# A change to a kernel

A Trainium2 kernel in raw Bass. Each change is traced through the code before it is run; then its result is given, and at the end why.

## The inputs

The reference program's inputs, by name, type and shape:

~~~text
x: float32 [12500, 32]
src: int32 [200000]
dst: int32 [200000]
edge_attr_3: float32 [200000, 3]
edge_attr_5: float32 [200000, 5]
edge_type_86: int32 [200000]
edge_weight1: float32 [200000, 1]
L0_gnn_W: float32 [6, 8, 8]
L1_gnn_weight: float32 [16, 32, 32]
L1_gnn_w_comp: float32 [86, 16]
L1_gnn_self_loop_weight: float32 [32, 32]
L1_gnn_A1_w: float32 [32, 32]
L1_gnn_A1_b: float32 [32]
L1_gnn_A2_w: float32 [32, 32]
L1_gnn_A2_b: float32 [32]
L1_gnn_rel_emb: float32 [86, 32]
~~~

## The kernel

This version passes the check below. Parts that the changes do not touch are left out, as marked.

~~~python
import concourse.bass as bass
from concourse import mybir
from contextlib import ExitStack
import numpy as np
F32 = mybir.dt.float32
I32 = mybir.dt.int32
I16 = mybir.dt.int16
U8 = mybir.dt.uint8
BF16 = mybir.dt.bfloat16
ALU = mybir.AluOpType
ACT = mybir.ActivationFunctionType
AX_X = mybir.AxisListType.X
N, F = 12500, 32
E = 200000
NREL, NBASE = 86, 16
P = 128
M = -(-N // P)
NPAD = M * P
NWIN = NPAD + P
J = 12
GE = P * J
FULL = E // GE
JT = -(-(E - FULL * GE) // P)
NG = FULL + 1
T = FULL * J + JT
EPAD = T * P
WN = 16
JH = J // 2
HW = JH * WN
NCH = 7
MC = M // NCH
MQ = P // F
MU = 3 * MQ
NU = -(-M // MU)
KA = F + 1
KT = KA + NBASE
C0, C1 = 9, 17
PASSES = -(-N // WN)
QS = [[0, 3, 5, 7, 9], [0, 5, 9, 13, 17]]
CQ = [3, 5]
NOWHERE = NWIN + 1
EPS = 1e-5
SUMS0, CENTRED0, SUMS1 = (slice(a * F, (a + 1) * F) for a in range(3))
OUT = [slice(0, 2 * F), SUMS1]
assert NOWHERE < 1 << 15 and NREL <= 1 << 8
assert NCH * MC == M and FULL % 2 == 0 and JT <= JH
def gathers_of_pass(q):
    return len(range(q, NG, 4)) * J - (J - JT if q == FULL % 4 else 0)
class Group:
    def __init__(self, i, r, k):
        self.i, self.r, self.k = i, r, k
        self.b = r % 2
        self.q = r % 4
        self.s = i * 4 + r
        self.tail = isinstance(self.s, int) and self.s == FULL
        self.nj = JT if self.tail else J
    def order(self):
        return self.k * NG + self.s + 1
    def order2(self):
        return self.k * len(range(self.b, NG, 2)) + self.i * 2 + self.r // 2 + 1
    def order4(self):
        return self.k * len(range(self.q, NG, 4)) + self.i + self.r // 4 + 1
    def halves(self):
        return -(-self.nj // JH), min(self.nj, JH) * WN
    def gathers(self):
        if self.tail:
            return gathers_of_pass(self.q)
        return self.i * J + (self.r // 4 + 1) * J
def unit(u):
    return slice(u * MU, min((u + 1) * MU, M))
def wait(eng, sem, n):
    if not isinstance(n, int) or n > 0:
        eng.wait_ge(sem, n)
def over_steps(eng, k, body, lag):
    def step(i, r):
        body([Group(i, r - d, k) if not isinstance(i, int) or 0 <= i * 4 + r - d < NG else None for d in range(lag + 1)])
    for t in range(4):
        step(0, t)
    with eng.Fori(0, FULL // 4 - 1) as i:
        for u in range(4):
            step(i, 4 + u)
    for t in range(FULL // 4 * 4, NG + lag):
        step(0, t)
def all_steps(body, lag):
    for s in range(NG + lag):
        body([Group(0, s - d, 0) if 0 <= s - d < NG else None for d in range(lag + 1)])
def build(nc, x, src_t, dst_t, dnext_t, dst, etype, edge, tile_first, tile_last, group_first, group_last, group_of_tile,
          place_first, ramp, cg, w0, w1, a1b, a2, a2b, relT, wcomp, out):
    h_table = [nc.dram_tensor(f"h_table{n}", (NPAD, F), F32).ap() for n in range(2)]
    dst_short = nc.dram_tensor("dst_short", (EPAD,), I16).ap()
    typ_short = nc.dram_tensor("typ_short", (EPAD,), U8).ap()
    p_table = nc.dram_tensor("p_table", (NWIN, 3 * KA), BF16).ap()
    with ExitStack() as ctx:
        def sb(name, shape, dt=F32):
            return ctx.enter_context(nc.sbuf_tensor(name, shape, dt))
        def sem(name):
            return ctx.enter_context(nc.semaphore(name))
        ps = ctx.enter_context(nc.psum_tensor("ps", [P, 8, 512], F32))
        G_ps = ps[:, 0:2, :]
        ex_ps = ps[:, 2:4, :]
        oT_ps = ps[0:2 * F, 4, :]
        o_ps = ps[0:HW, 5, 0:4 * F].rearrange("p (h o) -> p h o", h=2)
        win_ps = ps[0:3 * F, 6, 0:P]
        agg_ps = [ps[:, b, 0:MC * F].rearrange("p (m f) -> p m f", f=F) for b in range(2)]
        hT_ps = [ps[:, 2 + b, 0:MU // MQ * P] for b in range(2)]
        p_ps = [ps[:, 4 + b, 0:MU * KA] for b in range(2)]
        ramp_sb = sb("ramp_sb", [P, P + 2])
        iota_row, iota_col, node_in_tile = ramp_sb[:, 0:P], ramp_sb[:, P:P + 1], ramp_sb[0:HW, P + 1:P + 2]
        ident = sb("ident", [P, P])
        zero = sb("zero", [P, 3 * KA], BF16)
        eps = sb("eps", [P, 1])
        cg_sb = sb("cg_sb", [P, CQ[0], F])
        w0_sb = sb("w0_sb", [P, CQ[0], F])
        w0c = sb("w0c", [P, CQ[0], 2 * F])
        w0_sum = sb("w0_sum", [P, CQ[0]])
        w1_sb = sb("w1_sb", [P, CQ[1], F])
        a1b_sb = sb("a1b_sb", [F, KA])
        a2_sb = sb("a2_sb", [F, F])
        a2b_sb = sb("a2b_sb", [F, 1])
        relT_sb = sb("relT_sb", [F, NREL])
        relb_sb = sb("relb_sb", [F, NREL])
        p_w4 = sb("p_w4", [P, MQ * KA])
        rel_tab = sb("rel_tab", [NREL, KT])
        rel_left = sb("rel_left", [NREL, KT])
        rel_3 = sb("rel_3", [NREL, 3, KT], BF16)
        X = sb("X", [P, M, F])
        H = sb("H", [P, M, F])
        squares = sb("squares", [P, 2, MC, F])
        row_sum = sb("row_sum", [P, M])
        row_var = sb("row_var", [P, M])
        row_std = sb("row_std", [P, M])
        row_rstd = sb("row_rstd", [P, M])
        hT = sb("hT", [P, 2, MU // MQ * P])
        p_left = sb("p_left", [P, M, KA])
        h0 = p_left[:].rearrange("p m k -> p (m k)")[:, 0:M * F].rearrange("p (m f) -> p m f", f=F)
        h_rows = [h0, H[:]]
        aggT = sb("aggT", [3 * F, NWIN])
        bases = sb("bases", [1, 2, NG], I32)
        node_all = sb("node_all", [P, 2, NG])
        rel_all = sb("rel_all", [P, T])
        rel_group = sb("rel_group", [P, T])
        last_all = sb("last_all", [P, T])
        place = sb("place", [HW, NG, 2])
        span_max = sb("span_max", [1, 2])
        too_wide = sb("too_wide", [1, 2])
        beyond = sb("beyond", [1, 1], I32)
        idx = sb("idx", [P, T], I32)
        coef0 = sb("coef0", [P, 2, J, C0])
        dst_b = sb("dst_b", [P, 2, GE], I16)
        typ_b = sb("typ_b", [NREL, 2, GE], U8)
        p_win = sb("p_win", [P, 2, 3, KA], BF16)
        xg = sb("xg", [P, 4, J, F])
        S = sb("S", [P, 2, J, WN])
        dstT = sb("dstT", [P, J, P], BF16)
        typT = sb("typT", [NREL, J, P], BF16)
        prod = sb("prod", [P, J, F])
        dots = sb("dots", [P, J])
        score = sb("score", [P, J])
        score_r = sb("score_r", [P, J])
        att = sb("att", [P, J])
        coef1 = sb("coef1", [P, 2, J, C1])
        Z = sb("Z", [P, 2, J, C1 * WN])
        R = sb("R", [HW, 2, 2, P])
        G_sb = sb("G_sb", [P, CQ[1], 2, HW])
        oT_sb = sb("oT_sb", [2 * F, 2, HW])
        o_sb = sb("o_sb", [HW, 2, 2 * F])
        room = Z[:].rearrange("p b j z -> p (b j z)").bitcast(I32)
        dst_all, dnext_all, first_all, group_all = (room[:, i * T:(i + 1) * T] for i in range(4))
        scratch = sb("scratch", [P, 5 * NG + 2 * T], I32)
        base_all, place_all = scratch[:, 0:NG], scratch[0:HW, NG:3 * NG].rearrange("p (g h) -> p g h", h=2)
        group_row = [scratch[0:1, (3 + i) * NG:(4 + i) * NG] for i in range(2)]
        tile_row = [scratch[0:1, 5 * NG + i * T:5 * NG + (i + 1) * T] for i in range(2)]
# ... lines 173 to 185 left out
        span_set, span_max_set, wide_set, beyond_set = sem("span_set"), sem("span_max_set"), sem("wide_set"), sem("beyond_set")
        windows_set, place_set = sem("windows_set"), sem("place_set")
        pw_ps_ready, pw_set = sem("pw_ps_ready"), sem("pw_set")
        sum_set, centred_set, squares_set, var_set = sem("sum_set"), sem("centred_set"), sem("squares_set"), sem("var_set")
# ... lines 190 to 199 left out
        class Edge:
            def __init__(self, n):
                self.coef_in = [sem(f"coef_in{n}_{b}") for b in range(2)]
                self.rows_in = [sem(f"rows_in{n}_{b}") for b in range(2)]
                self.pwin_in = [sem(f"pwin_in{n}_{b}") for b in range(2)]
                self.gathered = [sem(f"gathered{n}_{q}") for q in range(4)]
# ... lines 206 to 233 left out
        block = ctx.enter_context(nc.Block())
        def all_passes(eng, passes, restart=None, finish=None):
            passes(0)
            eng.wait_ge(beyond_set, 1)
            too_far = eng.value_load(beyond[0:1, 0:1], min_val=0, max_val=1)
            with eng.If(too_far):
                if restart:
                    restart()
                with eng.Fori(1, PASSES + 1) as k:
                    passes(k)
                if finish:
                    finish()
        @block.sync
        def _(sp):
# ... lines 248 to 266 left out
            def store_h(n, c):
                table = h_table[n].rearrange("(p m) f -> p m f", m=M)
                sp.wait_ge(h_set, n * NCH + c + 1)
                sp.dma_start(table[:, c * MC:(c + 1) * MC, :], h_rows[n][:, c * MC:(c + 1) * MC, :])\
                  .then_inc(h_stored[n], 16)
            def store_p(u):
                table = p_table[0:NPAD, :].rearrange("(p m) k -> p m k", m=M)
                sp.wait_ge(p_set, u + 1)
                sp.dma_start(table[:, unit(u), :], p_rows[:, unit(u)].rearrange("p m a k -> p m (a k)")).then_inc(p_stored, 16)
            def edge_loads(n):
                L = layers[n]
                def tiles(g):
                    return slice(FULL * J, T) if g.tail else bass.ds(g.s * J, J)
                def pass_started(g):
                    if isinstance(g.s, int) and g.s < 2 and not isinstance(g.k, int):
                        sp.wait_ge(L.added, g.k * NG)
                        sp.nop().then_inc(L.load_go, 1)
                        sp.wait_ge(L.moved_on, g.k * 3)
                        sp.nop().then_inc(L.load_go, 1)
                def load_coefs(g):
                    wait(sp, L.Z_set, g.order() * 2 - 4)
                    sp.nop().then_inc(L.load_go, 1)
                    sp.dma_start(coef0[:, g.b, 0:g.nj, :], edge[:, tiles(g), :]).then_inc(L.coef_in[g.b], 16)
                def load_rows(g):
                    b, ne = g.b, g.nj * P
                    edges = slice(FULL * GE, EPAD) if g.tail else bass.ds(g.s * GE, GE)
                    wait(sp, L.typT_set, g.order() - 2)
                    sp.nop().then_inc(L.load_go, 1)
                    sp.dma_start(dst_b[:, b, 0:ne], dst_short[edges].partition_broadcast(P)).then_inc(L.rows_in[b], 16)
                    sp.dma_start(typ_b[:, b, 0:ne], typ_short[edges].partition_broadcast(NREL)).then_inc(L.rows_in[b], 16)
                def load_pwin(g):
                    base = sp.value_load(bases[0:1, n, bass.ds(g.s, 1)], min_val=0, max_val=NPAD)
                    wait(sp, L.ex_done, g.order() - 2)
                    sp.nop().then_inc(L.load_go, 1)
                    sp.dma_start(p_win[:, g.b].rearrange("p a k -> p (a k)"), p_table[bass.ds(base, P), :])\
                      .then_inc(L.pwin_in[g.b], 16)
                def early(g, groups):
                    return isinstance(g.s, int) and isinstance(g.k, int) and g.s < groups
                def loads(g):
                    pass_started(g)
                    if n == 0:
                        load_coefs(g)
                    else:
                        if not early(g, 2):
                            load_rows(g)
                        load_pwin(g)
# ... lines 313 to 342 left out
        def _(pool):
            def edge_gathers(n):
                L = layers[n]
                def gather(g):
                    wait(pool, L.summed, g.order() - 4)
                    pool.nop().then_inc(L.gather_go, 1)
                    for t in range(g.s * J, g.s * J + g.nj):
                        pool.indirect_dma_start(
                            xg[:, g.q, t - g.s * J, :], None, h_table[n],
                            bass.IndirectOffsetOnAxis(ap=idx[:, t:t + 1], axis=0)).then_inc(L.gathered[g.q], 16)
                def one_pass(k):
                    if not isinstance(k, int):
                        pool.wait_ge(L.added, k * NG)
                        pool.nop().then_inc(L.gather_go, 1)
                        pool.inc_swdge_sem(L.gathered, [16 * gathers_of_pass(q) for q in range(4)], mode="sub")
                        pool.nop().then_inc(L.recounted, 1)
                    for s in range(NG):
                        gather(Group(0, s, k))
# ... lines 361 to 367 left out
        def _(pe):
            def turn_agg(rows, c, used, count, done):
                wait(pe, used, count)
                for m in range(MC):
                    at = c * MC + m
                    last = pe.transpose(agg_ps[c % 2][:, m, :], aggT[rows, at:at + M * (P - 1) + 1:M], ident[rows, rows])
                last.then_inc(done, 1)
            def node_tables(u):
                if u < NU:
                    pe.wait_ge(h_set, NCH + -(-unit(u).stop // MC))
                    wait(pe, hT_set, u - 1)
                    for m in range(0, unit(u).stop - u * MU, MQ):
                        four = H[:, u * MU + m:min(u * MU + m + MQ, M), :].rearrange("p m f -> p (m f)")
                        last = pe.transpose(hT_ps[u % 2][0:four.shape[1], m * F:m * F + P], four, ident[:])
                    last.then_inc(h_turned, 1)
                if u >= 1:
                    v = u - 1
                    pe.wait_ge(hT_set, v + 1)
                    wait(pe, p_high_set, v - 1)
                    for m in range(0, unit(v).stop - v * MU, MQ):
                        k = min(MQ, M - v * MU - m)
                        last = pe.matmul(p_ps[v % 2][:, m * KA:(m + k) * KA], hT[0:k * F, v % 2, m * F:m * F + P],
                                         p_w4[0:k * F, 0:k * KA], start=True, stop=True)
                    last.then_inc(p_mm, 1)
            def edge_sums(n):
                L = layers[n]
                qs, cq = QS[n], CQ[n]
                no = OUT[n].stop - OUT[n].start
                weights = w0c if n == 0 else w1_sb
                def attention_rows(g):
                    pe.wait_ge(L.typT_set, g.order())
                    pe.wait_ge(L.pwin_in[g.b], g.order2() * 16)
                    wait(pe, L.coef_set, g.order() - 1)
                    for j in range(g.nj):
                        to = ex_ps[:, j // JH, j % JH * KT:j % JH * KT + KT]
                        for a in range(3):
                            pe.matmul(to, typT[:, j, :], rel_3[:, a, :], start=(a == 0), stop=False)
                        for a in range(3):
                            last = pe.matmul(to[:, 0:KA], dstT[:, j, :], p_win[:, g.b, a, :], start=False, stop=(a == 2))
                    last.then_inc(L.ex_done, 1)
                def project(g):
                    hh, w = g.halves()
                    pe.wait_ge(L.G_set, g.order())
                    wait(pe, L.oT_set, g.order() - 1)
                    for c in range(cq):
                        rows = P if c < cq - 1 else F
                        last = pe.matmul(oT_ps[0:no, 0:hh * w], weights[0:rows, c, :], G_sb[0:rows, c, 0:hh, 0:w],
                                         start=(c == 0), stop=(c == cq - 1))
                    last.then_inc(L.projected, 1)
                def turn(g):
                    hh, w = g.halves()
                    pe.wait_ge(L.oT_set, g.order())
                    wait(pe, L.o_set, g.order() - 1)
                    pe.nop().then_inc(L.turn_go, 1)
                    for h in range(hh):
                        last = pe.transpose(o_ps[0:w, h, 0:no], oT_sb[0:no, h, 0:w], ident[0:no, 0:no])
                    last.then_inc(L.turned, 1)
                def place_rows(g):
                    hh, w = g.halves()
                    pe.wait_ge(L.o_set, g.order())
                    pe.wait_ge(L.R_set, g.order())
                    wait(pe, L.added, g.order() - 1)
                    pe.nop().then_inc(L.turn_go, 1)
                    for h in range(hh):
                        last = pe.matmul(win_ps[OUT[n]], o_sb[0:w, h, 0:no], R[0:w, g.b, h, :], start=(h == 0),
                                         stop=(h == hh - 1), tile_position=(0, OUT[n].start))
                    last.then_inc(L.placed, 1)
                def sum_edges(g, back):
                    wait(pe, L.G_set, g.order() - 1)
                    pe.wait_ge(L.gathered[g.q], g.gathers() * 16)
                    pe.wait_ge(L.Z_set, g.order() * 2 - 1)
                    for j in range(g.nj):
                        if j == JH:
                            pe.wait_ge(L.Z_set, g.order() * 2)
                        bank = G_ps[:, j // JH, 0:cq * HW].rearrange("p (c j n) -> p c j n", c=cq, j=JH)
                        for q in range(4):
                            last = pe.matmul(bank[q * F:(q + 1) * F, 0:qs[q + 1] - qs[q], j % JH, :], xg[:, g.q, j, :],
                                             Z[:, g.b, j, qs[q] * WN:qs[q + 1] * WN], start=True, stop=True,
                                             tile_position=(0, q * F))
                        if j == g.nj - 1:
                            last.then_inc(L.summed, 1)
                        if back and j == min(g.nj, J // 3) - 1:
                            turn(back)
                        if back and j == min(g.nj, 2 * J // 3) - 1:
                            place_rows(back)
                def step(gs):
                    if n == 1 and gs[0]:
                        attention_rows(gs[0])
                    if gs[2]:
                        project(gs[2])
                    if gs[1]:
                        sum_edges(gs[1], gs[2])
                    elif gs[2]:
                        turn(gs[2])
                        place_rows(gs[2])
                def one_pass(k):
                    if not isinstance(k, int):
                        pe.wait_ge(L.recounted, k)
                        over_steps(pe, k, step, 2)
                    else:
                        all_steps(step, 2)
# ... lines 469 to 471 left out
            for q in range(MQ):
                pe.matmul(ps[q * F:(q + 1) * F, 6, 0:KA], a2_sb[:], a1b_sb[:], start=True, stop=True, tile_position=(0, q * F))
            pe.matmul(ps[0:NREL, 7, 0:KA], relb_sb[:], a1b_sb[:], start=True, stop=True).then_inc(pw_ps_ready, 1)
            pe.wait_ge(ident_set, 1)
            pe.wait_ge(w0_set, 3)
# ... lines 477 to 494 left out
        def _(act):
            def node_rows(n, c):
                if c < NCH:
                    act.wait_ge(agg_used if n else centred_set, c + 1)
                    if c >= 2:
                        act.wait_ge(var_set, n * NCH + c - 1)
                    act.activation(squares[:, c % 2], H[:, c * MC:(c + 1) * MC, :], ACT.Square).then_inc(squares_set, 1)
                if c >= 1:
                    act.wait_ge(var_set, n * NCH + c)
                    act.activation(row_std[:, (c - 1) * MC:c * MC], row_var[:, (c - 1) * MC:c * MC], ACT.Sqrt,
                                   bias=eps[:, 0:1], scale=1.0 / F).then_inc(std_set, 1)
            def node_tables(u):
                if u < NU:
                    act.wait_ge(h_turned, u + 1)
                    wait(act, p_mm, u - 1)
                    k, n = min(MQ, M - u * MU) * F, -(-(unit(u).stop - u * MU) // MQ) * P
                    act.activation(hT[0:k, u % 2, 0:n], hT_ps[u % 2][0:k, 0:n], ACT.Copy).then_inc(hT_set, 1)
                if u >= 1:
                    v = u - 1
                    act.wait_ge(p_mm, v + 1)
                    rows = p_ps[v % 2][:, 0:(unit(v).stop - v * MU) * KA].rearrange("p (m k) -> p m k", k=KA)
                    act.activation(p_left[:, unit(v), :], rows, ACT.Copy).then_inc(p_full_set, 1)
                    act.activation(p_rows[:, unit(v), 0, :], rows, ACT.Copy).then_inc(p_high_set, 1)
            def edge_copies(n):
                L = layers[n]
                cq = CQ[n]
                no = OUT[n].stop - OUT[n].start
                def attention(g):
                    act.wait_ge(L.score_set, g.order())
                    act.activation(score_r[:, 0:g.nj], score[:, 0:g.nj], ACT.Relu).then_inc(L.score_r_set, 1)
                    act.wait_ge(L.score_r_set, g.order())
                    act.activation(att[:, 0:g.nj], score_r[:, 0:g.nj], ACT.Tanh, scale=float(F) ** -0.5)\
                       .then_inc(L.att_set, 1)
                def copy_G(g):
                    hh, w = g.halves()
                    act.wait_ge(L.summed, g.order())
                    wait(act, L.projected, g.order() - 1)
                    bank = G_ps[:, 0:hh, 0:cq * HW].rearrange("p h (c w) -> p h c w", c=cq)
                    to = G_sb[:, 0:cq, 0:hh, 0:w].rearrange("p c h w -> p h c w")
                    act.activation(to[0:F, :, cq - 1, :], bank[0:F, :, cq - 1, 0:w], ACT.Copy)
                    act.activation(to[:, :, 0:cq - 1, :], bank[:, :, 0:cq - 1, 0:w], ACT.Copy).then_inc(L.G_set, 1)
                def copy_oT(g):
                    hh, w = g.halves()
                    act.wait_ge(L.projected, g.order())
                    wait(act, L.turned, g.order() - 1)
                    act.activation(oT_sb[0:no, 0:hh, 0:w], oT_ps[0:no, 0:hh * w].rearrange("p (h w) -> p h w", h=hh),
                                   ACT.Copy).then_inc(L.oT_set, 1)
                def copy_o(g):
                    hh, w = g.halves()
                    act.wait_ge(L.turned, g.order())
                    wait(act, L.placed, g.order() - 1)
                    act.activation(o_sb[0:w, 0:hh, 0:no], o_ps[0:w, 0:hh, 0:no], ACT.Copy).then_inc(L.o_set, 1)
                def step(gs):
                    if n == 1 and gs[1]:
                        attention(gs[1])
                    if gs[2]:
                        copy_G(gs[2])
                        copy_oT(gs[2])
                        copy_o(gs[2])
# ... lines 554 to 563 left out
            for q in range(MQ):
                at = slice(q * F, (q + 1) * F)
                act.activation(p_w4[at, q * KA:(q + 1) * KA], ps[at, 6, 0:KA], ACT.Copy).then_inc(pw_set, 1)
            act.activation(rel_tab[:, 0:KA], ps[0:NREL, 7, 0:KA], ACT.Copy).then_inc(pw_set, 1)
            act.wait_ge(short_set, 2)
            act.dma_start(dst_short.rearrange("(p t) -> p t", t=T), dst_16).then_inc(short_stored, 16)
# ... lines 570 to 577 left out
        def _(dve):
            def node_rows(n):
                for c in range(NCH + 2):
                    new, mid, old = (slice(a * MC, (a + 1) * MC) for a in (c, c - 1, c - 2))
                    o = n * NCH + c + 1
                    if n == 1 and c < NCH:
                        dve.wait_ge(centred_turned, c + 1)
                        dve.tensor_tensor(H[:, new, :], H[:, new, :], agg_ps[c % 2], ALU.add).then_inc(agg_used, 1)
                    if 1 <= c <= NCH:
                        dve.wait_ge(squares_set, o - 1)
                        dve.tensor_reduce(row_var[:, mid], squares[:, (c - 1) % 2], AX_X, ALU.add).then_inc(var_set, 1)
                    if n == 0 and c < NCH:
                        dve.wait_ge(x_in[c], 16)
                        dve.tensor_reduce(row_sum[:, new], X[:, new, :], AX_X, ALU.add).then_inc(sum_set, 1)
                    if c >= 2:
                        dve.wait_ge(std_set, o - 2)
                        dve.reciprocal(row_rstd[:, old], row_std[:, old]).then_inc(rstd_set, 1)
                    if n == 0 and c < NCH:
                        dve.wait_ge(sum_set, o)
                        dve.scalar_tensor_tensor(out=H[:, new, :], in0=row_sum[:, new].unsqueeze(2).broadcast_to([P, MC, F]),
                                                 scalar=-1.0 / F, in1=X[:, new, :], op0=ALU.mult, op1=ALU.add)\
                           .then_inc(centred_set, 1)
                    if c >= 2:
                        dve.wait_ge(rstd_set, o - 2)
                        dve.wait_ge(squares_set, o - 2)
                        dve.scalar_tensor_tensor(out=h_rows[n][:, old, :], in0=H[:, old, :], scalar=0.0,
                                                 in1=row_rstd[:, old].unsqueeze(2).broadcast_to([P, MC, F]),
                                                 op0=ALU.max, op1=ALU.mult).then_inc(h_set, 1)
            def split_p(c):
                at = unit(c)
                dve.wait_ge(p_high_set, c + 1)
                dve.tensor_tensor(p_left[:, at, :], p_left[:, at, :], p_rows[:, at, 0, :], ALU.subtract).then_inc(p_left_set, 1)
                dve.wait_ge(p_left_set, c + 1)
                dve.tensor_copy(p_rows[:, at, 1, :], p_left[:, at, :]).then_inc(p_mid_set, 1)
                dve.wait_ge(p_mid_set, c + 1)
                dve.tensor_tensor(p_rows[:, at, 2, :], p_left[:, at, :], p_rows[:, at, 1, :], ALU.subtract).then_inc(p_set, 1)
            def edge_work(n):
                L = layers[n]
                C = C0 if n == 0 else C1
                def tiles(v, g):
                    return v[:, FULL * J:T] if g.tail else v[:, bass.ds(g.s * J, J)]
                def one_hots(g):
                    b, nj, o = g.b, g.nj, g.order()
                    wait(dve, L.Z_set, o * 2 - 4)
                    dve.tensor_tensor(S[:, b, 0:nj, :], tiles(rel_all, g).unsqueeze(2).broadcast_to([P, nj, WN]),
                                      iota_row[:, 0:WN].unsqueeze(1).broadcast_to([P, nj, WN]), ALU.is_equal)\
                       .then_inc(L.S_set, 1)
                    if n == 1:
                        dve.tensor_copy(coef1[:, b, 0:nj, NBASE], tiles(last_all, g)).then_inc(L.last_set, 1)
                        dve.wait_ge(L.rows_in[b], g.order2() * 32)
                        wait(dve, L.ex_done, o - 1)
                        node = node_all[:, n, FULL:NG] if g.tail else node_all[:, n, bass.ds(g.s, 1)]
                        dve.tensor_scalar(dstT[:, 0:nj, :].rearrange("p j e -> p (j e)"), dst_b[:, b, 0:nj * P], node, None,
                                          ALU.is_equal).then_inc(L.dstT_set, 1)
                        dve.wait_ge(L.dstT_set, o)
                        dve.tensor_scalar(typT[:, 0:nj, :].rearrange("p j e -> p (j e)"), typ_b[:, b, 0:nj * P],
                                          iota_col[0:NREL], None, ALU.is_equal).then_inc(L.typT_set, 1)
                def banks(v, nj):
                    return v.rearrange("p (h j) f -> p h j f", j=min(nj, JH))
                def ex_rows(nj):
                    return ex_ps[:, 0:-(-nj // JH), 0:min(nj, JH) * KT].rearrange("p h (j k) -> p h j k", k=KT)
                def scores(g):
                    nj, o = g.nj, g.order()
                    rows = ex_rows(nj)
                    dve.wait_ge(L.gathered[g.q], g.gathers() * 16)
                    dve.wait_ge(L.ex_done, o)
                    dve.tensor_tensor(banks(prod[:, 0:nj, :], nj), banks(xg[:, g.q, 0:nj, :], nj), rows[:, :, :, 0:F],
                                      ALU.mult).then_inc(L.prod_set, 1)
                    dve.wait_ge(L.prod_set, o)
                    dve.tensor_reduce(dots[:, 0:nj], prod[:, 0:nj, :], AX_X, ALU.add).then_inc(L.dots_set, 1)
                    dve.wait_ge(L.dots_set, o)
                    two, jj = "p (h j) -> p h j", min(nj, JH)
                    dve.tensor_tensor(score[:, 0:nj].rearrange(two, j=jj), dots[:, 0:nj].rearrange(two, j=jj),
                                      rows[:, :, :, F], ALU.add).then_inc(L.score_set, 1)
                def coefficients(g):
                    nj = g.nj
                    dve.wait_ge(L.att_set, g.order())
                    dve.tensor_tensor(banks(coef1[:, g.b, 0:nj, 0:NBASE], nj), ex_rows(nj)[:, :, :, KA:KT],
                                      banks(att[:, 0:nj].unsqueeze(2).broadcast_to([P, nj, NBASE]), nj),
                                      ALU.mult).then_inc(L.coef_set, 1)
                def spread(g):
                    b, nj, o = g.b, g.nj, g.order()
                    if n == 0:
                        dve.wait_ge(L.coef_in[b], g.order2() * 16)
                        coef = coef0[:, b, 0:nj, :]
                    else:
                        dve.wait_ge(L.coef_set, o)
                        dve.wait_ge(L.last_set, o)
                        coef = coef1[:, b, 0:nj, :]
                    dve.wait_ge(L.S_set, o)
                    wait(dve, L.summed, o - 2)
                    for lo in range(0, nj, JH):
                        js, k = slice(lo, min(lo + JH, nj)), min(JH, nj - lo)
                        dve.tensor_tensor(Z[:, b, js, 0:C * WN].rearrange("p j (c n) -> p j c n", n=WN),
                                          coef[:, js, :].unsqueeze(3).broadcast_to([P, k, C, WN]),
                                          S[:, b, js, :].unsqueeze(2).broadcast_to([P, k, C, WN]),
                                          ALU.mult).then_inc(L.Z_set, 2 if g.tail else 1)
                    hh, w = g.halves()
                    wait(dve, L.placed, o - 2)
                    at = place[0:w, FULL, 0:hh] if g.tail else place[0:w, bass.ds(g.s, 1), :].rearrange("p a h -> p (a h)")
                    dve.tensor_tensor(R[0:w, b, 0:hh, :], at.unsqueeze(2).broadcast_to([w, hh, P]),
                                      iota_row[0:w].unsqueeze(1).broadcast_to([w, hh, P]), ALU.is_equal)\
                       .then_inc(L.R_set, 1)
                def add(g):
                    base = dve.value_load(bases[0:1, n, bass.ds(g.s, 1)], min_val=0, max_val=NPAD)
                    dve.wait_ge(L.placed, g.order())
                    wait(dve, L.added, g.order() - 1)
                    window = aggT[OUT[n], bass.ds(base, P)]
                    dve.tensor_tensor(window, window, win_ps[OUT[n]], ALU.add).then_inc(L.added, 1)
                def step(gs):
                    if n == 1 and gs[1]:
                        scores(gs[1])
                    if gs[0]:
                        one_hots(gs[0])
                    if n == 1 and gs[1]:
                        coefficients(gs[1])
                    if gs[3]:
                        add(gs[3])
                    if gs[1]:
                        spread(gs[1])
                def restart():
                    dve.wait_ge(L.added, NG)
                    dve.memset(aggT[OUT[n], :], 0.0).then_inc(L.restarted, 1)
                    dve.tensor_scalar(rel_all[:], rel_group[:], float(WN), None, ALU.add).then_inc(L.restarted, 1)
                    dve.tensor_scalar(node_all[:, n, :], node_all[:, n, :], float(-WN), None, ALU.add).then_inc(L.restarted, 1)
                    dve.tensor_scalar(bases[:, n, :], bases[:, n, :], float(-WN), None, ALU.add).then_inc(L.restarted, 1)
                    dve.tensor_copy(place[:].rearrange("p g h -> p (g h)"), node_in_tile.broadcast_to([HW, NG * 2]))\
                       .then_inc(L.restarted, 1)
                    dve.wait_ge(L.restarted, 5)
                def one_pass(k):
                    if not isinstance(k, int):
                        dve.wait_ge(L.added, k * NG)
                        dve.tensor_scalar(rel_all[:], rel_all[:], float(-WN), None, ALU.add).then_inc(L.moved_on, 1)
                        dve.tensor_scalar(node_all[:, n, :], node_all[:, n, :], float(WN), None, ALU.add).then_inc(L.moved_on, 1)
                        dve.tensor_scalar(bases[:, n, :], bases[:, n, :], float(WN), float(NPAD), ALU.add, ALU.min)\
                           .then_inc(L.moved_on, 1)
                        dve.wait_ge(L.moved_on, k * 3)
                        dve.wait_ge(L.recounted, k)
                    over_steps(dve, k, step, 3)
                dve.wait_ge(agg_cleared, 1)
                all_passes(dve, one_pass, restart, lambda: dve.wait_ge(L.added, (PASSES + 1) * NG))
                dve.wait_ge(L.added, NG)
                dve.nop().then_inc(sums_done, 1)
            dve.memset(zero[:], 0.0).then_inc(pad_zero, 1)
            dve.memset(eps[:], EPS).then_inc(eps_set, 1)
            dve.memset(p_w4[:], 0.0).then_inc(p_w4_zero, 1)
            node_rows(0)
            dve.wait_ge(consts_in, 16)
            dve.wait_ge(windows_in, 16 * 12)
            dve.tensor_tensor(rel_all[:], dst_all, first_all, ALU.subtract).then_inc(windows_set, 1)
            dve.tensor_tensor(rel_group[:], dst_all, group_all, ALU.subtract).then_inc(windows_set, 1)
            dve.tensor_tensor(last_all[:], dst_all, dnext_all, ALU.not_equal).then_inc(windows_set, 1)
            for n in range(2):
                dve.tensor_tensor(node_all[:, n, :], base_all, iota_col.broadcast_to([P, NG]), ALU.add)\
                   .then_inc(windows_set, 1)
            dve.tensor_tensor(place[:], place_all, base_all[0:HW].unsqueeze(2).broadcast_to([HW, NG, 2]), ALU.subtract)\
               .then_inc(place_set, 1)
            dve.wait_ge(place_set, 1)
            dve.tensor_scalar(place[:], place[:], node_in_tile, None, ALU.add).then_inc(windows_set, 1)
            dve.tensor_tensor(tile_row[1].bitcast(F32), tile_row[1], tile_row[0], ALU.subtract).then_inc(span_set, 1)
            dve.tensor_tensor(span, group_row[1], group_row[0], ALU.subtract).then_inc(span_set, 1)
            dve.wait_ge(span_set, 2)
            dve.tensor_reduce(span_max[:, 0:1], tile_row[1].bitcast(F32), AX_X, ALU.max).then_inc(span_max_set, 1)
            dve.tensor_reduce(span_max[:, 1:2], span, AX_X, ALU.max).then_inc(span_max_set, 1)
            dve.wait_ge(span_max_set, 2)
            dve.tensor_scalar(too_wide[:, 0:1], span_max[:, 0:1], float(WN), None, ALU.is_ge).then_inc(wide_set, 1)
            dve.tensor_scalar(too_wide[:, 1:2], span_max[:, 1:2], float(P), None, ALU.is_ge).then_inc(wide_set, 1)
            dve.wait_ge(wide_set, 2)
            dve.tensor_tensor(beyond[:], too_wide[:, 0:1], too_wide[:, 1:2], ALU.max).then_inc(beyond_set, 1)
            dve.tensor_tensor(ident[:], iota_row, iota_col.broadcast_to([P, P]), ALU.is_equal).then_inc(ident_set, 1)
            dve.wait_ge(weights_in, 128)
            dve.tensor_tensor(w0c[:, :, 0:F], w0_sb[:], cg_sb[:], ALU.mult).then_inc(w0_set, 1)
            dve.wait_ge(w0_set, 1)
            dve.tensor_reduce(w0_sum[:], w0c[:, :, 0:F], AX_X, ALU.add).then_inc(w0_set, 1)
            dve.wait_ge(w0_set, 2)
            dve.scalar_tensor_tensor(out=w0c[:, :, F:2 * F], in0=w0_sum[:].unsqueeze(2).broadcast_to([P, CQ[0], F]),
                                     scalar=-1.0 / F, in1=w0c[:, :, 0:F], op0=ALU.mult, op1=ALU.add).then_inc(w0_set, 1)
            dve.tensor_scalar(relb_sb[:], relT_sb[:], a2b_sb[:, 0:1], None, ALU.add).then_inc(relb_set, 1)
            dve.wait_ge(pw_set, 1 + MQ)
            dve.tensor_copy(rel_3[:, 0, :], rel_tab[:]).then_inc(rel_3_set, 1)
            dve.wait_ge(rel_3_set, 1)
            dve.tensor_tensor(rel_left[:], rel_tab[:], rel_3[:, 0, :], ALU.subtract).then_inc(rel_left_set, 1)
            dve.wait_ge(rel_left_set, 1)
            dve.tensor_copy(rel_3[:, 1, :], rel_left[:]).then_inc(rel_3_set, 1)
            dve.wait_ge(rel_3_set, 2)
            dve.tensor_tensor(rel_3[:, 2, :], rel_left[:], rel_3[:, 1, :], ALU.subtract).then_inc(rel_3_set, 1)
            dve.wait_ge(words_in, 32)
            dve.tensor_copy(dst_16, dst_words).then_inc(short_set, 1)
            dve.tensor_copy(typ_8, typ_words).then_inc(short_set, 1)
            dve.wait_ge(windows_set, 6)
            edge_work(0)
            dve.wait_ge(h_stored[0], 16 * NCH)
            node_rows(1)
            for u in range(NU):
                split_p(u)
            for c in range(NCH):
                dve.wait_ge(agg_turned, c + 1)
                xc = X[:, c * MC:(c + 1) * MC, :]
                dve.tensor_tensor(xc, xc, agg_ps[c % 2], ALU.add).then_inc(x_set, 1)
            edge_work(1)
            for c in range(NCH):
                dve.wait_ge(agg_turned, NCH + c + 1)
                xc = X[:, c * MC:(c + 1) * MC, :]
                dve.scalar_tensor_tensor(out=xc, in0=agg_ps[c % 2], scalar=0.0, in1=xc,
                                         op0=ALU.max, op1=ALU.add).then_inc(out_set, 1)
def _cg_table():
    import math
# ... lines 785 to 798 left out
    def su2(l1, l2, l3):
        c = np.zeros((2 * l1 + 1, 2 * l2 + 1, 2 * l3 + 1), dtype=np.complex128)
        for m1 in range(-l1, l1 + 1):
            for m2 in range(-l2, l2 + 1):
                if -l3 <= m1 + m2 <= l3:
                    c[m1 + l1, m2 + l2, m1 + m2 + l3] = coeff(l1, m1, l2, m2, l3, m1 + m2)
        return c
    def real(l):
        q = np.zeros((2 * l + 1, 2 * l + 1), dtype=np.complex128)
        for m in range(-l, 0):
            q[l + m, l + abs(m)] = 1 / np.sqrt(2)
            q[l + m, l - abs(m)] = -1j / np.sqrt(2)
        q[l, l] = 1.0
        for m in range(1, l + 1):
            q[l + m, l + abs(m)] = (-1) ** m / np.sqrt(2)
            q[l + m, l - abs(m)] = 1j * (-1) ** m / np.sqrt(2)
        return (-1j) ** l * q
# ... lines 816 to 818 left out
    first = {0: 0, 1: 1, 2: 4}
# ... lines 820 to 828 left out
def _quarters(w, layer):
    w = np.asarray(w)
    to = np.zeros((4, F, CQ[layer], F), w.dtype)
    for q in range(4):
        lo, hi = QS[layer][q:q + 2]
        to[q, :, 0:hi - lo] = w[lo:hi].transpose(1, 0, 2)
    return to.reshape(P, CQ[layer], F)
def kernel(x, src, dst, edge_attr_3, edge_attr_5, edge_type_86, edge_weight1, L0_gnn_W, L1_gnn_weight, L1_gnn_w_comp,
# ... lines 837 to 839 left out
    def pad(a, n, value=0):
        a = np.asarray(a)
        return np.concatenate([a, np.full((n - a.shape[0],) + a.shape[1:], value, a.dtype)])
    def turned(a):
        return a.reshape((T, P) + a.shape[1:]).swapaxes(0, 1)
# ... lines 845 to 853 left out
    arrays = {
# ... lines 855 to 868 left out
        "ramp": np.concatenate([np.tile(steps.T, (P, 1)), steps, steps % WN], axis=1),
# ... lines 870 to 880 left out
    args = [nc.dram_tensor(k, v.shape, mybir.dt.from_np(v.dtype), kind="ExternalInput").ap() for k, v in arrays.items()]
    args.append(nc.dram_tensor("out_0_dram", (N, F), F32, kind="ExternalOutput").ap())
# ... lines 883 to 886 left out
~~~

## The check

Each version is built for the chip and then run in the instruction-level simulator with its race detector on. The run must end, and the outputs must be finite and agree with the reference within bounds. A version can fail by a data race, a semaphore race, a deadlock, NaN or inf, wrong values, a read of memory that it has not written, or a refusal by the build. The simulator fills memory that was never written with NaN and refuses most reads of bytes that still belong to an earlier tile.

## Change 1, to the kernel above

~~~diff
--- before.py
+++ after.py
@@ -101,6 +101,9 @@
         oT_ps = ps[0:2 * F, 4, :]
         o_ps = ps[0:HW, 5, 0:4 * F].rearrange("p (h o) -> p h o", h=2)
         win_ps = ps[0:3 * F, 6, 0:P]
+        node_ps, type_ps = ps[:, 6, P:P + NG], ps[0:NREL, 6, P + NG:P + NG + 1]
+        S_ps = ps[:, 7, 0:2 * J * WN].rearrange("p (b j n) -> p b j n", b=2, j=J)
+        iota_ps = ps[:, 7, 2 * J * WN:2 * J * WN + P]
         agg_ps = [ps[:, b, 0:MC * F].rearrange("p (m f) -> p m f", f=F) for b in range(2)]
         hT_ps = [ps[:, 2 + b, 0:MU // MQ * P] for b in range(2)]
         p_ps = [ps[:, 4 + b, 0:MU * KA] for b in range(2)]
@@ -136,7 +139,7 @@
         h_rows = [h0, H[:]]
         aggT = sb("aggT", [3 * F, NWIN])
         bases = sb("bases", [1, 2, NG], I32)
-        node_all = sb("node_all", [P, 2, NG])
+        node_all = sb("node_all", [P, NG])
         rel_all = sb("rel_all", [P, T])
         rel_group = sb("rel_group", [P, T])
         last_all = sb("last_all", [P, T])
@@ -150,7 +153,6 @@
         typ_b = sb("typ_b", [NREL, 2, GE], U8)
         p_win = sb("p_win", [P, 2, 3, KA], BF16)
         xg = sb("xg", [P, 4, J, F])
-        S = sb("S", [P, 2, J, WN])
         dstT = sb("dstT", [P, J, P], BF16)
         typT = sb("typT", [NREL, J, P], BF16)
         prod = sb("prod", [P, J, F])
@@ -614,24 +616,27 @@
             def edge_work(n):
                 L = layers[n]
                 C = C0 if n == 0 else C1
+                node = node_ps if n else node_all[:]
                 def tiles(v, g):
                     return v[:, FULL * J:T] if g.tail else v[:, bass.ds(g.s * J, J)]
                 def one_hots(g):
                     b, nj, o = g.b, g.nj, g.order()
                     wait(dve, L.Z_set, o * 2 - 4)
-                    dve.tensor_tensor(S[:, b, 0:nj, :], tiles(rel_all, g).unsqueeze(2).broadcast_to([P, nj, WN]),
-                                      iota_row[:, 0:WN].unsqueeze(1).broadcast_to([P, nj, WN]), ALU.is_equal)\
+                    dve.tensor_tensor(S_ps[:, b, 0:nj, :], tiles(rel_all, g).unsqueeze(2).broadcast_to([P, nj, WN]),
+                                      iota_ps[:, 0:WN].unsqueeze(1).broadcast_to([P, nj, WN]), ALU.is_equal)\
                        .then_inc(L.S_set, 1)
                     if n == 1:
-                        dve.tensor_copy(coef1[:, b, 0:nj, NBASE], tiles(last_all, g)).then_inc(L.last_set, 1)
+                        one = iota_ps[:, 1:2]
+                        dve.tensor_tensor(coef1[:, b, 0:nj, NBASE], tiles(last_all, g), one.broadcast_to([P, nj]), ALU.mult)\
+                           .then_inc(L.last_set, 1)
                         dve.wait_ge(L.rows_in[b], g.order2() * 32)
                         wait(dve, L.ex_done, o - 1)
-                        node = node_all[:, n, FULL:NG] if g.tail else node_all[:, n, bass.ds(g.s, 1)]
-                        dve.tensor_scalar(dstT[:, 0:nj, :].rearrange("p j e -> p (j e)"), dst_b[:, b, 0:nj * P], node, None,
-                                          ALU.is_equal).then_inc(L.dstT_set, 1)
+                        first = node[:, FULL:NG] if g.tail else node[:, bass.ds(g.s, 1)]
+                        dve.tensor_tensor(dstT[:, 0:nj, :].rearrange("p j e -> p (j e)"), dst_b[:, b, 0:nj * P],
+                                          first.broadcast_to([P, nj * P]), ALU.is_equal).then_inc(L.dstT_set, 1)
                         dve.wait_ge(L.dstT_set, o)
-                        dve.tensor_scalar(typT[:, 0:nj, :].rearrange("p j e -> p (j e)"), typ_b[:, b, 0:nj * P],
-                                          iota_col[0:NREL], None, ALU.is_equal).then_inc(L.typT_set, 1)
+                        dve.tensor_tensor(typT[:, 0:nj, :].rearrange("p j e -> p (j e)"), typ_b[:, b, 0:nj * P],
+                                          type_ps.broadcast_to([NREL, nj * P]), ALU.is_equal).then_inc(L.typT_set, 1)
                 def banks(v, nj):
                     return v.rearrange("p (h j) f -> p h j f", j=min(nj, JH))
                 def ex_rows(nj):
@@ -670,13 +675,13 @@
                         js, k = slice(lo, min(lo + JH, nj)), min(JH, nj - lo)
                         dve.tensor_tensor(Z[:, b, js, 0:C * WN].rearrange("p j (c n) -> p j c n", n=WN),
                                           coef[:, js, :].unsqueeze(3).broadcast_to([P, k, C, WN]),
-                                          S[:, b, js, :].unsqueeze(2).broadcast_to([P, k, C, WN]),
+                                          S_ps[:, b, js, :].unsqueeze(2).broadcast_to([P, k, C, WN]),
                                           ALU.mult).then_inc(L.Z_set, 2 if g.tail else 1)
                     hh, w = g.halves()
                     wait(dve, L.placed, o - 2)
                     at = place[0:w, FULL, 0:hh] if g.tail else place[0:w, bass.ds(g.s, 1), :].rearrange("p a h -> p (a h)")
                     dve.tensor_tensor(R[0:w, b, 0:hh, :], at.unsqueeze(2).broadcast_to([w, hh, P]),
-                                      iota_row[0:w].unsqueeze(1).broadcast_to([w, hh, P]), ALU.is_equal)\
+                                      iota_ps[0:w].unsqueeze(1).broadcast_to([w, hh, P]), ALU.is_equal)\
                        .then_inc(L.R_set, 1)
                 def add(g):
                     base = dve.value_load(bases[0:1, n, bass.ds(g.s, 1)], min_val=0, max_val=NPAD)
@@ -699,7 +704,7 @@
                     dve.wait_ge(L.added, NG)
                     dve.memset(aggT[OUT[n], :], 0.0).then_inc(L.restarted, 1)
                     dve.tensor_scalar(rel_all[:], rel_group[:], float(WN), None, ALU.add).then_inc(L.restarted, 1)
-                    dve.tensor_scalar(node_all[:, n, :], node_all[:, n, :], float(-WN), None, ALU.add).then_inc(L.restarted, 1)
+                    dve.tensor_scalar(node, node, float(-WN), None, ALU.add).then_inc(L.restarted, 1)
                     dve.tensor_scalar(bases[:, n, :], bases[:, n, :], float(-WN), None, ALU.add).then_inc(L.restarted, 1)
                     dve.tensor_copy(place[:].rearrange("p g h -> p (g h)"), node_in_tile.broadcast_to([HW, NG * 2]))\
                        .then_inc(L.restarted, 1)
@@ -708,7 +713,7 @@
                     if not isinstance(k, int):
                         dve.wait_ge(L.added, k * NG)
                         dve.tensor_scalar(rel_all[:], rel_all[:], float(-WN), None, ALU.add).then_inc(L.moved_on, 1)
-                        dve.tensor_scalar(node_all[:, n, :], node_all[:, n, :], float(WN), None, ALU.add).then_inc(L.moved_on, 1)
+                        dve.tensor_scalar(node, node, float(WN), None, ALU.add).then_inc(L.moved_on, 1)
                         dve.tensor_scalar(bases[:, n, :], bases[:, n, :], float(WN), float(NPAD), ALU.add, ALU.min)\
                            .then_inc(L.moved_on, 1)
                         dve.wait_ge(L.moved_on, k * 3)
@@ -727,9 +732,10 @@
             dve.tensor_tensor(rel_all[:], dst_all, first_all, ALU.subtract).then_inc(windows_set, 1)
             dve.tensor_tensor(rel_group[:], dst_all, group_all, ALU.subtract).then_inc(windows_set, 1)
             dve.tensor_tensor(last_all[:], dst_all, dnext_all, ALU.not_equal).then_inc(windows_set, 1)
-            for n in range(2):
-                dve.tensor_tensor(node_all[:, n, :], base_all, iota_col.broadcast_to([P, NG]), ALU.add)\
-                   .then_inc(windows_set, 1)
+            for node in (node_all[:], node_ps):
+                dve.tensor_tensor(node, base_all, iota_col.broadcast_to([P, NG]), ALU.add).then_inc(windows_set, 1)
+            dve.tensor_copy(iota_ps, iota_row).then_inc(windows_set, 1)
+            dve.tensor_copy(type_ps, iota_col[0:NREL]).then_inc(windows_set, 1)
             dve.tensor_tensor(place[:], place_all, base_all[0:HW].unsqueeze(2).broadcast_to([HW, NG, 2]), ALU.subtract)\
                .then_inc(place_set, 1)
             dve.wait_ge(place_set, 1)
@@ -764,7 +770,7 @@
             dve.wait_ge(words_in, 32)
             dve.tensor_copy(dst_16, dst_words).then_inc(short_set, 1)
             dve.tensor_copy(typ_8, typ_words).then_inc(short_set, 1)
-            dve.wait_ge(windows_set, 6)
+            dve.wait_ge(windows_set, 8)
             edge_work(0)
             dve.wait_ge(h_stored[0], 16 * NCH)
             node_rows(1)
~~~

### Trace

1. Hunks in order.
- Views: `node_ps` = bank 6 columns 128..258 (NG = 131), `type_ps` = bank 6 column 259 on partitions 0..85, `S_ps` = bank 7 columns 0..383, `iota_ps` = bank 7 columns 384..511.
- `node_all` shrinks to [P, NG]; SBUF `S` is removed.
- `one_hots`: writes `S_ps`, reads `iota_ps`; the `last_all` copy becomes a multiply; `dstT` reads `node_ps` and `typT` reads `type_ps` through `tensor_tensor`.
- `spread`: Z reads `S_ps`, R reads `iota_ps`.
- `restart`, `one_pass`: update `node`.
- Setup: writes `node_all`, `node_ps`, `iota_ps`, `type_ps`, each incrementing `windows_set`.
- The wait on `windows_set` goes from 6 to 8.

2. Sizes. GE = 1536, FULL = 130, NG = 131. Bank 6 ends at column 260 of 512. Bank 7 holds 2·12·16 = 384 plus 128 = 512 and is exactly full. All views lie inside their banks.

3. Count on `windows_set`. Before: 3 + 2 + 1 (the `place` update) = 6. After: 3 + 2 + 2 + 1 = 8. The wait for 8 needs every increment and orders these writes before `edge_work(0)`.

4. Operand legality. The Trainium skill, page "PSUM — Partial Sum Buffer", allows a VectorE instruction one PSUM tensor input and only 4-byte writes to PSUM. S: input `iota_ps`, output `S_ps`, fp32. `coef1`, `dstT`, `typT`, Z and R each have one PSUM input, and the outputs are in SBUF. The setup writes are fp32. S reads and writes bank 7 within one instruction on one engine. Each instruction fits the rule. `iota_ps[:, 1:2]` is column 1 of the ramp row, 1.0 if `steps` counts from 0; the definition of `steps` is left out.

5. Bank 7 in setup: do the new writes meet the old users? The old users are these lines.
- PE: `pe.matmul(ps[0:NREL, 7, 0:KA], relb_sb[:], a1b_sb[:], start=True, stop=True).then_inc(pw_ps_ready, 1)`.
- ACT: `act.activation(rel_tab[:, 0:KA], ps[0:NREL, 7, 0:KA], ACT.Copy).then_inc(pw_set, 1)`.

The matmul reads `relb_sb`, which DVE writes with `relb_set` later in its program than `dve.tensor_copy(iota_ps, iota_row)`. The PE waits before these matmuls (lines 469 to 471) are left out. Between the PSUM writes and `relb_set`, DVE waits on its own `place_set`, `span_set`, `wide_set` and `w0_set`. The setup writes are therefore plausibly finished before the bank 7 matmul, provided PE waits on `relb_set`. The matmul's `start=True` clears bits and not data, so columns 384..511 keep the iota. `S_ps` overlaps columns 0..32, but its first write comes after `dve.wait_ge(pw_set, 1 + MQ)` = 5, which follows ACT's copy into `rel_tab`. That overlap is ordered.

6. Bank 6 in setup. `pe.matmul(ps[q * F:(q + 1) * F, 6, 0:KA], a2_sb[:], a1b_sb[:], ...)` writes all four quadrants. Whether it runs after DVE's writes of `node_ps` and `type_ps` depends on the same unprinted waits, and this is left undecided.

7. Bank 7 in the edge loops. The printed PE and ACT edge code uses banks 0 to 6 (`G_ps` 0-1, `ex_ps` 2-3, `oT_ps` 4, `o_ps` 5, `win_ps` 6). Only DVE touches bank 7. S for group o is written after `wait(dve, L.Z_set, o * 2 - 4)`, which covers both Z reads of slot b by group o−2. For o = 3 this is Z_set ≥ 2. `spread` reads after `dve.wait_ge(L.S_set, o)`. These waits are the ones that guarded SBUF `S`, and they still cover write and read. Layer 0 uses `node_all[:]` and never reads bank 6 in `one_hots`, so its only bank 6 access on DVE is `add`, behind `L.placed`.

8. Bank 6 in layer 1: does `one_hots` read it while PE writes `win_ps`? PE writes `win_ps[OUT[1]]`, with OUT[1] = SUMS1 = partitions 64..95, quadrant 2, in `place_rows`. `node_ps` spans all 128 partitions, and `type_ps` spans 0..85, so both include quadrant 2. The same page states that two engines on one bank and quadrant collide even at disjoint columns. An ordering is needed between `place_rows` and the `dstT` and `typT` instructions.

9. The steps by group number s, with order = s + 1 in pass 0.
- DVE step t: `scores(t-1)`, `one_hots(t)`, `coefficients(t-1)`, `add(t-3)`, `spread(t-1)`.
- PE step u: `attention_rows(u)`, `project(u-2)`, `sum_edges(u-1)`, which contains `place_rows(u-2)` at j = 7.

`dstT(t)` waits `L.rows_in` and `L.ex_done` ≥ o − 1 = t, meaning `attention_rows(t-1)` at the start of PE step t−1 is complete. Later in that same PE step comes `place_rows(t-3)`. Its waits are `o_set` ≥ t−2 (ACT), `R_set` ≥ t−2 (DVE step t−2) and `added` ≥ t−3, meaning `add(t-4)` in DVE step t−1. The surrounding `sum_edges(t-2)` waits `Z_set` ≥ 2(t−1), from `spread(t-2)` at the end of DVE step t−1. None of these comes from DVE step t.

10. The other direction. DVE's wait for that write is `dve.wait_ge(L.placed, g.order())` in `add(t-3)`, which stands after `one_hots(t)` in the step. Earlier waits on `placed` are `add(t-4)`, needing t−3 (`place_rows(t-4)`), and `wait(dve, L.placed, o - 2)` in `spread(t-2)`, needing (t−1) − 2 = t−3, the same group. Neither covers `place_rows(t-3)`, which raises `placed` to t−2.

11. Real numbers.
- t = 0, 1, 2: no `place_rows` can be in flight. `place_rows(0)` needs `Z_set` ≥ 4 from `spread(1)` at the end of DVE step 2.
- t = 3: DVE passes `ex_done` ≥ 3 and reads `node_ps[:, 3]` broadcast over 1536 elements, then `type_ps`. PE, released by `spread(1)`, runs `sum_edges(1)` and reaches `place_rows(0)`, writing bank 6 partitions 64..95 columns 0..127. The two streams start from the same event, and no semaphore joins them until `add(0)`.
- t = 60: `dstT(60)` against `place_rows(57)`, the same gap.
- t = 130, the tail: `node[:, FULL:NG]` against `place_rows(127)`.

PE's write and DVE's read of bank 6, quadrant 2, are unordered from group 3 to the last group.

12. Data in bank 6. `place_rows` uses `start=(h == 0)` and writes columns 0..127 only, so `node_ps` and `type_ps` keep their values. `hT_ps`, `p_ps` and `agg_ps` use banks 0 to 5. The updates in `restart` and `one_pass` follow waits on `L.added`, when PE is out of bank 6. These raise no second fault.

13. Weighing. The counts agree, the operands are legal and bank 7 is guarded. The setup overlap in bank 6 is possible but rests on unprinted lines, and it would be the same kind of fault. The missing order between `place_rows(t-3)` and the bank 6 reads in `one_hots(t)` exists on every schedule in layer 1, first at t = 3. The bytes are disjoint, so the failure is a bank conflict rather than a byte overlap. The forecast is a data race reported as a PSUM bank conflict on bank 6.

Verdict before the run: it fails with a data race (chance of passing: 17 in 100).

### Result

The version failed with a data race.

~~~text
PsumBankConflict: PSUM bank conflict (core 0): PE WRITE(ps) and the earlier DVE READ(ps) both use PSUM bank 6, partitions 64-95, and nothing orders them: the earlier instruction is DVE instruction #813 and engine PE is only synchronized with DVE instructions through #806.
Prior Instruction I-54242 : DVE TensorTensor wait:S[ex_done1]>=3 out=[dt.bfloat16@dstT_set:[[1536, 128], [1, 1536]]] in=[dt.int16@dst_b_set+1536:[[3072, 128], [1, 1536]], dt.float32@ps_set+3203:[[4096, 128], [0, 1536]]] op=AluOpType.is_equal  update:S[dstT_set1]++1
Current Instruction I-31755 :  PE Matmult out=[dt.float32@ps_set+265216:[[4096, 32], [1, 128]]] in=[dt.float32@R_set:[[512, 96], [1, 128]], dt.float32@o_sb_set:[[128, 96], [1, 32]]] start_tensor_calc=True stop_tensor_calc=False tile_size=(128, 32) tile_position=(0, 64) 
~~~

## Trying a fix

Steps 8 to 11 found this. The prior DVE instruction #813 is `dstT(3)`, with `ex_done1` >= 3 and `node_ps[:, 3]` at offset 3203; the current PE instruction is `place_rows(0)` at (0, 64). PE knows DVE only through #806. `typT` has the same gap.

~~~diff
--- before.py
+++ after.py
@@ -632,4 +632,5 @@
                         dve.wait_ge(L.rows_in[b], g.order2() * 32)
                         wait(dve, L.ex_done, o - 1)
+                        wait(dve, L.placed, o - 3)
                         first = node[:, FULL:NG] if g.tail else node[:, bass.ds(g.s, 1)]
                         dve.tensor_tensor(dstT[:, 0:nj, :].rearrange("p j e -> p (j e)"), dst_b[:, b, 0:nj * P],
~~~

Group t now reads bank 6 after `place_rows(t-3)`. The next writer, `place_rows(t-2)`, follows `attention_rows(t)`, whose `typT_set` wait covers both reads. A deadlock is the new risk, but `place_rows(t-3)` needs DVE work only through step t-1, ACT's copies included. Later passes already start with everything added. No count or space changes. A hidden fault in later layer 1 work or the tail remains possible. Chance of passing: 88 in 100.

The patched version passed the check.

The run confirms that the build, the race detector and the outputs accept the added wait; the patched version was not run on a chip. The patch cures the fault, for `typT` too, since it follows `dstT` on DVE. It gives up the overlap of `dstT(t)` with `place_rows(t-3)`, which bank 6 cannot allow, and keeps the whole change. By the code, moving `add` above `one_hots` in `step` would order these two as well; that was not run.

## Why change 1 failed

The rule that decides the case is in the Trainium skill, page "PSUM — Partial Sum Buffer": two engines must not use one bank and quadrant at the same time, even at disjoint columns. In the original kernel these operands were in SBUF, and DVE's printed edge code reached bank 6 only in `add`, behind `L.placed`.

By that page a chip would be harmed where the accesses overlap in time: `PSUM_COLLISION`, status 1004, wrong reads (not run).

The trace in hindsight. Steps 8 to 11 decided it, and they hold: step 8 applied the bank and quadrant rule to `node_ps`, and step 11 named the reported case.

Steps 4 (`steps`), 5 and 6 (PE's setup waits) rested on left-out lines and said so. The patched version keeps the setup writes in banks 6 and 7 and passed the check, which settles the doubts of steps 5 and 6 for the simulator only. The message does not show the `type_ps` read or the later groups of step 11. No run tested those apart: the one added wait orders them too.

To carry over. When a raw Bass change moves an operand from SBUF into free columns of a PSUM bank, list every other engine's access to that bank and quadrant, and find a semaphore wait, or a chain of them, that orders each new read or write against each of them. Disjoint columns give no protection.
